# A change to a kernel

A Trainium2 kernel in Tile for eight cores. Each change is traced through the code before it is run; then its result is given, and at the end why.

## The reference

~~~python
import numpy as np
import jax
import jax.numpy as jnp
def _softmax(x, axis=-1):
    return jax.nn.softmax(x, axis=axis)
def _gelu(x):
    return jax.nn.gelu(x, approximate=True)
def _silu(x):
    return jax.nn.silu(x)
def _sigmoid(x):
    return jax.nn.sigmoid(x)
def _layernorm(x, axis=-1, eps=1e-05):
    m = jnp.mean(x, axis=axis, keepdims=True)
    v = jnp.var(x, axis=axis, keepdims=True)
    return (x - m) / jnp.sqrt(v + eps)
def _scatter_add(tgt, idx, src, axis=0):
    return tgt.at[idx].add(src)
def _segment_sum(src, seg, n):
    return jax.ops.segment_sum(src, seg, n)
kernel_name = 'mk_adj_resnorm_d1_adj_r2_5ab0a3'
def setup_float32(seed: int=0):
    np.random.seed(seed)
    _w = jnp.asarray
    def _rec_inputs():
        import jax
        import jax.numpy as jnp
        _gk = jax.random.key(0)
        x = -0.0002928 + 1 * jax.random.normal(jax.random.fold_in(_gk, 1), (8192, 256), jnp.float32)
        _a = jax.random.bernoulli(jax.random.fold_in(_gk, 2), 0.00195312, (8192, 8192))
        _a = jnp.logical_or(_a, jnp.swapaxes(_a, -1, -2))
        _a = jnp.logical_or(_a, jnp.eye(8192, dtype=bool))
        _af = _a.astype(jnp.float32)
        _af = _af * jax.random.uniform(jax.random.fold_in(_gk, 3), (8192, 8192), jnp.float32, 0.05, 1)
        adj = _af
        return (x, adj)
    x, adj = _rec_inputs()
    def _L0_gnn_setup():
        import jax, jax.numpy as jnp
        import numpy as np
        EPS = 1e-08
        key = jax.random.key(0)
        k1, k2, k3, k4 = jax.random.split(key, 4)
        N, IN, OUT = (4096, 256, 256)
        x = jax.random.normal(k1, (N, IN), dtype=jnp.float32)
        adj = jax.random.uniform(k2, (N, N), dtype=jnp.float32)
        W = jax.random.normal(k3, (OUT, IN), dtype=jnp.float32) * (1.0 / np.sqrt(IN))
        b = jax.random.normal(k4, (OUT,), dtype=jnp.float32) * 0.01
        return {'x': x, 'adj': adj, 'W': W, 'b': b}
    _L0_gnn_all = _L0_gnn_setup()
    _L0_gnn_in = {k: v for k, v in _L0_gnn_all.items() if k in ('W', 'b')}
    del _L0_gnn_all
    return {'x': x, 'adj': adj, 'L0_gnn_W': _L0_gnn_in['W'], 'L0_gnn_b': _L0_gnn_in['b']}
def reference_float32(x, adj, L0_gnn_W, L0_gnn_b):
    import jax
    import jax.numpy as jnp
    def _L0_gnn_ref(x, adj, W, b):
        import jax, jax.numpy as jnp
        import numpy as np
        EPS = 1e-08
        deg = adj.sum(axis=1)
        dis = (deg + EPS) ** (-0.5)
        a_norm = dis[:, None] * adj * dis[None, :]
        h = a_norm @ x
        return h @ W.T + b
    x = _layernorm(x + _L0_gnn_ref(x, adj, L0_gnn_W, L0_gnn_b), axis=-1)
    return x
_drawn_inputs = setup_float32
def setup_float32(seed=0):
    import zlib
    import numpy as np
    out = dict(_drawn_inputs(seed))
    spreads = {}
    factors = {'L0_gnn_b': 6.272}
    for name, (base, spread) in spreads.items():
        noise = np.random.default_rng([zlib.crc32(name.encode()), seed]).standard_normal(out[name].shape)
        drawn = base * np.exp(spread * noise) if base else spread * noise
        out[name] = jnp.asarray(drawn.astype(out[name].dtype))
    for name, factor in factors.items():
        out[name] = (out[name] * factor).astype(out[name].dtype)
    return out
def setup_inputs():
    return {k: jnp.asarray(v).astype(jnp.bfloat16) for k, v in setup_float32(0).items()}
def reference(**inputs):
    out = reference_float32(**{k: v.astype(jnp.float32) for k, v in inputs.items()})
    return jax.tree.map(lambda v: v.astype(jnp.bfloat16), out)
~~~

## The kernel

This version passes the check below.

~~~python
from concourse import mybir
import concourse.bass as bass
from concourse.libnrt import PhysicalAddress, get_dma_mask_from_physical, logical_to_physical_core_id
from concourse.masks import make_identity
F32 = mybir.dt.float32
BF16 = mybir.dt.bfloat16
ACT = mybir.ActivationFunctionType
ALU = mybir.AluOpType
ENG = mybir.EngineType
NB = 5
class Op:
    def __init__(self, eng, dur, fn, deps, prio):
        self.eng, self.dur, self.fn, self.deps, self.prio = eng, dur, fn, deps, prio
        self.end = None
class Plan:
    LAT = {"DMA": 1.9, "NET": 0.1, "SP": 0.0}
    def __init__(self):
        self.ops = []
    def op(self, eng, dur, fn, deps=(), prio=5):
        o = Op(eng, dur, fn, [d for d in deps if d is not None], prio)
        self.ops.append(o)
        return o
    def ready(self, o):
        return max([d.end + (0.02 if d.eng == o.eng else self.LAT.get(d.eng, 0.12)) for d in o.deps], default=0.0)
    def run(self):
        free, left = {}, list(self.ops)
        while left:
            best = {}
            for n, o in enumerate(left):
                if any(d.end is None for d in o.deps):
                    continue
                best.setdefault(o.eng, []).append((self.ready(o), o.prio, n, o))
            pick = None
            for eng, cands in best.items():
                t = max(free.get(eng, 0.0), min(c[0] for c in cands))
                c = min((c for c in cands if c[0] <= t), key=lambda c: (c[1], c[2]))
                if pick is None or t < pick[0]:
                    pick = (t, c[3])
            t, o = pick
            o.start, o.end = t, t + o.dur
            free[o.eng] = t if o.eng == "NET" else o.end
            left.remove(o)
            if o.fn is not None:
                o.fn()
def input_shard_spec():
    return {"adj": (("core_a", "core_b", "hbm"), None)}
def kernel(tc, ins, outs):
    nc = tc.nc
    x, adj, W, b = ins["x"], ins["adj"], ins["L0_gnn_W"], ins["L0_gnn_b"]
    out = outs[0]
    pid = nc.sync.partition_id()
    adj_v = adj[:, :].rearrange("(k b r s) (q f) -> k b s q r f", k=8, b=2, r=32, s=2, q=4)
    x_v = x[:, :].rearrange("(q h k b c s) d -> k h b q c (s d)", q=4, h=2, k=8, b=2, c=32, s=2)
    out_k = out[:, :].rearrange("(R k n) d -> k R (n d)", R=8, k=8)
    out_own = out[:, :].rearrange("(R k b r s) d -> R k b s r d", R=8, k=8, b=2, r=32, s=2)
    land = nc.dram_tensor("land", [8192, 256], BF16)
    land_k = land[:, :].rearrange("(R k n) d -> k R (n d)", R=8, k=8)
    land_rows = land[:, :].rearrange("(R k b r s) d -> R k b s r d", R=8, k=8, b=2, r=32, s=2)
    with (
        tc.sbuf_pool(name="const", bufs=1) as const,
        tc.sbuf_pool(name="big", bufs=1) as big,
        tc.sbuf_pool(name="stage", bufs=NB) as stage,
        tc.sbuf_pool(name="small", bufs=2) as small,
        tc.sbuf_pool(name="work", bufs=2) as work,
        tc.psum_pool(name="acc", bufs=1) as accp,
        tc.psum_pool(name="ps", bufs=1) as ps,
        tc.psum_pool(name="po", bufs=2) as po,
    ):
        AT = [big.tile([128, 32, 128, 2], BF16, name=f"AT{k}") for k in range(8)]
        X = [big.tile([128, 2, 2, 512], BF16, name=f"X{k}") for k in range(8)]
        ev = [small.tile([128, 32], F32, name=f"ev{k}", bufs=1) for k in range(8)]
        for k in range(8):
            nc.gpsimd.memset(ev[k][:], 0.0)
        srow = [small.tile([128, 32], F32, name=f"srow{k}", bufs=1) for k in range(8)]
        for k in range(8):
            nc.gpsimd.memset(srow[k][:], 0.0)
        S = [[small.tile([128, 128], F32, name=f"S{i}{e}", bufs=1) for e in range(2)] for i in range(2)]
        for i in range(2):
            for e in range(2):
                nc.gpsimd.memset(S[i][e][:], 0.0)
        mps = ps.tile([128, 512], F32, name="mps")
        bank_of = [(0, 0), (0, 1), (1, 0), (1, 1), (2, 0), (2, 1), (3, 0), (4, 0)]
        last_in = [1, 3, 5, 6, 7]
        banks = [accp.tile([128, 2, 2, 128], F32, name=f"acc{g}") for g in range(5)]
        acc = [banks[g][:, e] for g, e in bank_of]
        mine = [const.tile([128, 256], BF16, name=f"mine{k}") for k in range(8)]
        xown = const.tile([128, 8, 256], BF16, name="xown")
        bias = const.tile([128, 256], BF16, name="bias")
        wsb = const.tile([128, 2, 256], BF16, name="wsb")
        WT = const.tile([128, 2, 256], BF16, name="WT")
        disown = const.tile([128, 8], F32, name="disown")
        def split(ap):
            return ap.rearrange("(q c) f -> q c f", q=4)
        zero = const.tile([128, 512], BF16, name="zero")
        nc.vector.memset(zero[:], 0.0)
        epsd = const.tile([128, 1], F32, name="epsd")
        nc.vector.memset(epsd[:], 1e-8)
        epsl = const.tile([128, 1], F32, name="epsl")
        nc.vector.memset(epsl[:], 1e-5)
        first = const.tile([128, 1], F32, name="first")
        nc.scalar.activation(first[:], epsl[:], ACT.Sqrt)
        ones = const.tile([128, 1], F32, name="ones")
        nc.vector.memset(ones[:], 1.0)
        identb = const.tile([128, 128], BF16, name="identb")
        make_identity(nc, identb[:])
        identf = const.tile([128, 128], F32, name="identf")
        make_identity(nc, identf[:])
        Q = const.tile([128, 32], F32, name="Q")
        nc.vector.tensor_reduce(
            Q[:], identf[:].rearrange("p (q r) -> p r q", q=4), axis=mybir.AxisListType.X, op=ALU.add
        )
        Mq = const.tile([128, 4], F32, name="Mq")
        nc.vector.tensor_reduce(
            Mq[:], identf[:, 0:32].rearrange("p (q e) -> p q e", q=4), axis=mybir.AxisListType.X, op=ALU.add
        )
        Ma = const.tile([128, 8], F32, name="Ma")
        nc.vector.tensor_reduce(
            Ma[:], identf[:, 0:32].rearrange("p (q e) -> p e q", q=4), axis=mybir.AxisListType.X, op=ALU.add
        )
        with tc.collective(
            replica_groups=[list(range(8))], shared_outs=[e[0:32] for e in ev] + [land[:, :]], sems=16
        ) as cc:
            sems = cc.sems
            T = {}
            plan = Plan()
            op = plan.op
            def load_slice(k, a):
                T[k, a] = stage.tile([128, 2048], BF16, name="T")
                nc.sync.dma_start(out=T[k, a][:], in_=adj_v[k, a // 2, a % 2])
            def load_x(k, h, b_):
                nc.sync.dma_start(out=X[k][:, h, b_], in_=x_v[k, h, b_])
            def transpose(k, a):
                nc.vector.transpose(
                    AT[k][:, :, 32 * a : 32 * a + 32, :].rearrange("p m i s -> p m (i s)").bitcast(F32),
                    T[k, a][:].bitcast(F32).rearrange("p (m c) -> p m c", c=32),
                )
            def sum_act(k, a, lo, hi, e):
                junk = work.tile([128, 2048], BF16, name="junk", bufs=1)
                nc.scalar.activation(
                    junk[:, lo:hi], T[k, a][:, lo:hi], ACT.Copy,
                    accum_out=S[k % 2][e][:, a : a + 1],
                )
            def sum_vec(eng, k, a, lo, hi, e):
                eng.tensor_reduce(
                    S[k % 2][e][:, a : a + 1], T[k, a][:, lo:hi], axis=mybir.AxisListType.X, op=ALU.add
                )
            def dr(k):
                return mps[:, 64 + 32 * k : 96 + 32 * k]
            def deg(k):
                for e in range(2):
                    nc.tensor.matmul(dr(k), lhsT=S[k % 2][e][:], rhs=Q[:], start=e == 0, stop=e == 1)
            def power(k):
                nc.scalar.activation(srow[k][0:4, :], dr(k)[0:4, :], ACT.Sqrt, bias=epsd[0:4, :])
            def bcast(k):
                inc = cc.remote_dma_broadcast_einops(
                    ev[k][0:32].rearrange_multi_partition("(R g) f -> R g f", g=4),
                    srow[k][0:4, :],
                    remote_sem=sems[k],
                    repeat="R p f -> S R p f",
                )
                cc.wait_inc(sems[k], inc, acquire=[ev[k][0:32]])
            exs = {}
            def expand(k):
                exs[k] = small.tile([128, 4, 32], F32, name="ex", bufs=2)
                nc.vector.tensor_tensor(
                    exs[k][:],
                    ev[k][:].unsqueeze(1).broadcast_to([128, 4, 32]),
                    Mq[:].unsqueeze(2).broadcast_to([128, 4, 32]),
                    op=ALU.mult,
                )
            def dmat(k):
                nc.tensor.matmul(
                    mps[:, 8 * k : 8 * k + 8], lhsT=exs[k][:].rearrange("p q r -> p (q r)"), rhs=Ma[:],
                    start=True, stop=True,
                )
            def scale(eng, k, h, a):
                v = X[k][:, h, a // 2, 256 * (a % 2) : 256 * (a % 2) + 256]
                d = Dsb[:, k, 4 * h + a : 4 * h + a + 1]
                if eng == "ACT":
                    nc.scalar.activation(v, v, ACT.Copy, scale=d)
                else:
                    nc.vector.tensor_scalar_mul(v, v, d)
            Dsb = const.tile([128, 8, 8], F32, name="Dsb")
            def d_copy(k):
                nc.vector.reciprocal(Dsb[:, k], mps[:, 8 * k : 8 * k + 8])
            def own_expand(k):
                exs["o", k] = small.tile([128, 4, 32], F32, name="exo", bufs=2)
                nc.gpsimd.tensor_tensor(
                    exs["o", k][:],
                    srow[k][:].unsqueeze(1).broadcast_to([128, 4, 32]),
                    Ma[:, 0:4].unsqueeze(2).broadcast_to([128, 4, 32]),
                    op=ALU.mult,
                )
            def own_mat(k):
                nc.tensor.matmul(
                    mps[:, 320 + k : 321 + k], lhsT=exs["o", k][:].rearrange("p q r -> p (q r)"), rhs=ones[:],
                    start=True, stop=True,
                )
            def mm(j, i, h, stop):
                for t in range(4):
                    b_, s = t // 2, t % 2
                    for half in range(2):
                        lo = 256 * s + 128 * half
                        nc.tensor.matmul(
                            acc[i][:, half],
                            lhsT=X[j][:, h, b_, lo : lo + 128],
                            rhs=AT[i][:, 16 * h + 2 * j + b_, :, s],
                            start=False,
                            stop=stop and t == 3 and half == 1,
                        )
            fin = {}
            def f_copy(k):
                hT = fin["h", k] = work.tile([128, 2, 128], BF16, name="hT")
                nc.scalar.copy(hT[:].rearrange("p h r -> p (h r)"), acc[k][:].rearrange("p h r -> p (h r)"))
            def f_mat(k):
                o = fin["o", k] = po.tile([128, 256], F32, name="o")
                for h in range(2):
                    nc.tensor.matmul(
                        o[:], lhsT=fin["h", k][:, h, :], rhs=WT[:, h, :], start=h == 0, stop=h == 1
                    )
            def f_norm(k):
                o = fin["o", k]
                y = work.tile([128, 256], F32, name="y")
                nc.vector.scalar_tensor_tensor(
                    y[:], o[:], disown[:, k : k + 1], xown[:, k, :], op0=ALU.mult, op1=ALU.add
                )
                st = work.tile([128, 6], F32, name="st")
                nc.vector.bn_stats(st[:], y[:])
                mv = work.tile([128, 2], F32, name="mv")
                nc.vector.bn_aggr(mv[:], st[:])
                rs = work.tile([128, 1], F32, name="rs")
                sd = work.tile([128, 1], F32, name="sd")
                nc.scalar.activation(sd[:], mv[:, 1:2], ACT.Sqrt, bias=epsl[:])
                nc.vector.reciprocal(rs[:], sd[:])
                nc.vector.tensor_scalar(
                    mine[k][:], y[:], mv[:, 0:1], rs[:], op0=ALU.subtract, op1=ALU.mult
                )
            def zero_banks():
                for bank in banks:
                    nc.tensor.matmul(
                        bank[:].rearrange("p e h r -> p (e h r)"), lhsT=zero[:, 0:128], rhs=zero[:],
                        start=True, stop=False,
                    )
            def w_transpose(h, t):
                wps = po.tile([128, 128], BF16, name="wps", tag="o")
                nc.tensor.transpose(wps[:], wsb[:, t, 128 * h : 128 * h + 128], identb[:])
                nc.vector.tensor_copy(WT[:, h, 128 * t : 128 * t + 128], wps[:])
            def load_own(a):
                xo = x[:, :].rearrange("(R n) d -> R n d", R=8)[bass.ds(pid, 1)]
                xo = xo.rearrange("o (k b r s) d -> o b s r k d", k=8, b=2, r=32, s=2)
                nc.sync.dma_start(out=xown[32 * a : 32 * a + 32], in_=xo[0, a // 2, a % 2])
            def dma(ns, fn, deps=()):
                return op("DMA", ns, None, [op("SP", 0.57, fn, deps)])
            V, A, P, E = "DVE", "ACT", "POOL", "PE"
            zb = op(E, 2.2, zero_banks, prio=0)
            L, tr, sm, dg, bc, sc, un, oe, om = {}, {}, {}, {}, {}, {}, {}, {}, {}
            done_units = {}
            order = [(k, a) for k in range(8) for a in range(4)]
            for k in range(8):
                for a in range(4):
                    n = 4 * k + a
                    free = []
                    if n >= NB:
                        old = order[n - NB]
                        free = [tr[old]] + sm[old]
                    L[k, a] = dma(1.59, lambda k=k, a=a: load_slice(k, a), free)
                    tr[k, a] = op(V, 1.14, lambda k=k, a=a: transpose(k, a), [L[k, a]], prio=5)
                    gone = [dg[k - 2]] if k >= 2 else []
                    if a < 3:
                        sm[k, a] = [op(A, 1.91, lambda k=k, a=a: sum_act(k, a, 0, 2048, 0), [L[k, a]] + gone, prio=5)]
                    else:
                        sm[k, a] = [
                            op(A, 1.06, lambda k=k, a=a: sum_act(k, a, 0, 1024, 0), [L[k, a]] + gone, prio=0),
                            op(V, 1.14, lambda k=k, a=a: sum_vec(nc.vector, k, a, 1024, 2048, 1), [L[k, a]] + gone, prio=0),
                        ]
                xl = {
                    (h, b_): dma(0.4, lambda k=k, h=h, b_=b_: load_x(k, h, b_)) for h in range(2) for b_ in range(2)
                }
                dg[k] = op(E, 0.3, lambda k=k: deg(k), sum([sm[k, a] for a in range(4)], []) + [zb], prio=0)
                pw = op(A, 0.17, lambda k=k: power(k), [dg[k]], prio=-1)
                bc[k] = op("NET", 1.7, None, [op(P, 0.1, lambda k=k: bcast(k), [pw], prio=-1)])
                oe[k] = op(P, 0.4, lambda k=k: own_expand(k), [pw] + ([om[k - 2]] if k >= 2 else []))
                om[k] = op(E, 0.2, lambda k=k: own_mat(k), [oe[k]], prio=1)
                ex = op(V, 0.2, lambda k=k: expand(k), [bc[k]], prio=-1)
                dm = op(E, 0.2, lambda k=k: dmat(k), [ex], prio=0)
                dcp = op(V, 0.12, lambda k=k: d_copy(k), [dm], prio=-1)
                for h in range(2):
                    for a in range(4):
                        eng, dur = (A, 0.31) if h == 1 and a < 3 else (V, 0.2)
                        sc[k, h, a] = op(
                            eng, dur, lambda eng=eng, k=k, h=h, a=a: scale(eng, k, h, a), [dcp, xl[h, a // 2]], prio=1
                        )
                todo = [(j, k) for j in range(k)] + [(k, i) for i in range(k + 1)]
                for j, i in todo:
                    for h in range(2):
                        late = j >= 6
                        prio = (100 + 10 * i + j) if late else 10 + max(i, j)
                        deps = [sc[j, h, a] for a in range(4)] + [tr[i, a] for a in range(4)]
                        last = j == 7 and h == 1
                        if last:
                            need = [i] if i not in last_in or i > 5 else [i, i - 1]
                            deps += [u for (jj, ii, hh), u in un.items() if ii in need]
                        un[j, i, h] = op(
                            E, 0.53, lambda j=j, i=i, h=h, s=last and i in last_in: mm(j, i, h, s), deps, prio
                        )
            wl = dma(0.4, lambda: nc.sync.dma_start(out=wsb[:], in_=W[:, :].rearrange("(t p) d -> p t d", p=128)))
            bl = dma(0.3, lambda: nc.sync.dma_start(out=bias[:], in_=b[:].partition_broadcast(128)))
            xo = [dma(0.5, lambda a=a: load_own(a)) for a in range(4)]
            xb = [
                op(P, 0.63, lambda k=k: nc.gpsimd.tensor_tensor(xown[:, k, :], xown[:, k, :], bias[:], op=ALU.add),
                   [bl] + xo)
                for k in range(8)
            ]
            wt = None
            for h in range(2):
                for t in range(2):
                    wt = op(E, 0.3, lambda h=h, t=t: w_transpose(h, t), [wl, wt], prio=1)
            ow = op(V, 0.07, lambda: nc.vector.reciprocal(disown[:], mps[:, 320:328]), [om[k] for k in range(8)], prio=0)
            fm = {}
            fn = {}
            for k in range(8):
                g = k | 1 if k < 6 else k
                fc = op(A, 0.3, lambda k=k: f_copy(k), [un[7, g, 1], un[7, k, 1], fm.get(k - 2)], prio=2)
                fm[k] = op(E, 0.27, lambda k=k: f_mat(k), [fc, wt, fn.get(k - 2)], prio=0)
                fn[k] = op(V, 1.25, lambda k=k: f_norm(k), [fm[k], ow, xb[k]], prio=2)
            with tc.manual_schedule():
                plan.run()
            for arm in tc.SwitchCoreId([ENG.Pool, ENG.SP], n=128):
                rank = arm.logical % 8
                if rank:
                    dst = logical_to_physical_core_id(arm.logical - rank, arm.node_id_4)
                    pa = PhysicalAddress.from_phys(dst, node_id=arm.node_id_4)
                    mask = get_dma_mask_from_physical(arm.pa.phys, dst)
                    keep, m = 0, mask
                    while bin(keep).count("1") < 8:
                        low = m & -m
                        keep |= low
                        m ^= low
                    for k in range(8):
                        cc.remote_dma(
                            land_rows[rank, k],
                            mine[k][:],
                            remote_sem=sems[8 + k],
                            pid=pa.pnc,
                            routing_id=pa.rid,
                            dma_engine_mask=keep,
                        )
                else:
                    for k in range(8):
                        for b_ in range(2):
                            nc.sync.dma_start(
                                out=out_own[0, k, b_],
                                in_=mine[k][64 * b_ : 64 * b_ + 64],
                            )
                        cc.wait_inc(sems[8 + k], 7 * 8, acquire=[land_k[k]])
                        nc.sync.dma_start(out=out_k[k, 1:8], in_=land_k[k, 1:8])
~~~

## The check

Each version is built for the chip and then run in the instruction-level simulator with its race detector on. The run must end, and the outputs must be finite and agree with the reference within bounds. A version can fail by a data race, a semaphore race, a deadlock, NaN or inf, wrong values, a read of memory that it has not written, or a refusal by the build. The simulator fills memory that was never written with NaN and refuses most reads of bytes that still belong to an earlier tile. Tile gives a tile its slot at its first write; tiles of one tag take their slots in the order in which the code first writes them, while other ready work may be reordered; a deadlock over slots is found when the kernel is built. The race detector takes semaphore waits and drains, with what follows from them, as order. Queue order serves between TensorE's matmuls and transposes, except in the row-tile case below; on another engine it does not order a compute instruction's write after an earlier compute instruction's read, whatever the distance. It also counts as data races, when nothing orders them, two engines on one PSUM bank and 32-partition quadrant, reads included; two matmuls from different row tiles of one tiling mode into one bank and quadrant; and two Pool instructions in which different Q7 cores both read or both write the same 16 partitions, the cores being counted from each operand's start partition. A wait on an engine's compute instruction covers its earlier compute instructions. Most reads of SBUF or PSUM bytes last written under another tensor's name are refused, padding included.

## Change 1, to the kernel above

~~~diff
--- before.py
+++ after.py
@@ -141,8 +141,11 @@
                     accum_out=S[k % 2][e][:, a : a + 1],
                 )
             def sum_vec(eng, k, a, lo, hi, e):
-                eng.tensor_reduce(
-                    S[k % 2][e][:, a : a + 1], T[k, a][:, lo:hi], axis=mybir.AxisListType.X, op=ALU.add
+                mid = (lo + hi) // 2
+                junk = work.tile([128, 640], BF16, name="junkv", bufs=1)
+                eng.scalar_tensor_tensor(
+                    junk[:, 0 : mid - lo], T[k, a][:, lo:mid], 1.0, T[k, a][:, mid:hi],
+                    op0=ALU.mult, op1=ALU.add, accum_out=S[k % 2][e][:, a : a + 1],
                 )
             def dr(k):
                 return mps[:, 64 + 32 * k : 96 + 32 * k]
@@ -178,6 +181,8 @@
                 d = Dsb[:, k, 4 * h + a : 4 * h + a + 1]
                 if eng == "ACT":
                     nc.scalar.activation(v, v, ACT.Copy, scale=d)
+                elif eng == "POOL":
+                    nc.gpsimd.tensor_scalar_mul(v, v, d)
                 else:
                     nc.vector.tensor_scalar_mul(v, v, d)
             Dsb = const.tile([128, 8, 8], F32, name="Dsb")
@@ -249,8 +254,10 @@
                 xo = x[:, :].rearrange("(R n) d -> R n d", R=8)[bass.ds(pid, 1)]
                 xo = xo.rearrange("o (k b r s) d -> o b s r k d", k=8, b=2, r=32, s=2)
                 nc.sync.dma_start(out=xown[32 * a : 32 * a + 32], in_=xo[0, a // 2, a % 2])
+            issue = []
             def dma(ns, fn, deps=()):
-                return op("DMA", ns, None, [op("SP", 0.57, fn, deps)])
+                issue.append(op("SP", 0.57, fn, list(deps) + issue[-1:]))
+                return op("DMA", ns, None, [issue[-1]])
             V, A, P, E = "DVE", "ACT", "POOL", "PE"
             zb = op(E, 2.2, zero_banks, prio=0)
             L, tr, sm, dg, bc, sc, un, oe, om = {}, {}, {}, {}, {}, {}, {}, {}, {}
@@ -266,12 +273,16 @@
                     L[k, a] = dma(1.59, lambda k=k, a=a: load_slice(k, a), free)
                     tr[k, a] = op(V, 1.14, lambda k=k, a=a: transpose(k, a), [L[k, a]], prio=5)
                     gone = [dg[k - 2]] if k >= 2 else []
-                    if a < 3:
+                    if a < 2:
                         sm[k, a] = [op(A, 1.91, lambda k=k, a=a: sum_act(k, a, 0, 2048, 0), [L[k, a]] + gone, prio=5)]
                     else:
+                        n_act = 1024 if a == 2 else 768
                         sm[k, a] = [
-                            op(A, 1.06, lambda k=k, a=a: sum_act(k, a, 0, 1024, 0), [L[k, a]] + gone, prio=0),
-                            op(V, 1.14, lambda k=k, a=a: sum_vec(nc.vector, k, a, 1024, 2048, 1), [L[k, a]] + gone, prio=0),
+                            op(A, 0.2 + n_act / 1200, lambda k=k, a=a, n=n_act: sum_act(k, a, 0, n, 0),
+                               [L[k, a]] + gone, prio=0),
+                            op(V, 0.08 + (2048 - n_act) / 1920,
+                               lambda k=k, a=a, n=n_act: sum_vec(nc.vector, k, a, n, 2048, 1),
+                               [L[k, a]] + gone, prio=0),
                         ]
                 xl = {
                     (h, b_): dma(0.4, lambda k=k, h=h, b_=b_: load_x(k, h, b_)) for h in range(2) for b_ in range(2)
@@ -286,7 +297,7 @@
                 dcp = op(V, 0.12, lambda k=k: d_copy(k), [dm], prio=-1)
                 for h in range(2):
                     for a in range(4):
-                        eng, dur = (A, 0.31) if h == 1 and a < 3 else (V, 0.2)
+                        eng, dur = {3: (P, 0.4), 4: (A, 0.4), 5: (A, 0.4), 6: (A, 0.4)}.get(4 * h + a, (V, 0.2))
                         sc[k, h, a] = op(
                             eng, dur, lambda eng=eng, k=k, h=h, a=a: scale(eng, k, h, a), [dcp, xl[h, a // 2]], prio=1
                         )
~~~

### Trace

1. The diff, hunk by hunk.
   - Hunk 1: `sum_vec` becomes a `scalar_tensor_tensor` over two halves of a `T` slice. It adds a `work` tile `junkv` [128, 640] BF16 with `bufs=1`, and `accum_out` into `S[k % 2][e][:, a:a+1]`.
   - Hunk 2: `scale` gains a Pool branch, in place on `X[k]`, with scalar `Dsb[:, k, ...]`.
   - Hunk 3: `issue` chains every planned SP load behind the one before it.
   - Hunk 4: slice a = 2 is now also split between ACT and DVE; a = 3 splits at 768.
   - Hunk 5: quarter (h 0, a 3) moves to Pool, and durations change.

2. Shapes in `sum_vec`. For a = 2, `lo, hi` = 1024, 2048, so `mid` = 1536, both inputs are 512 wide and the output is `junk[:, 0:512]`. For a = 3, 768 and 2048 give `mid` = 1408; both inputs and `junk[:, 0:640]` are 640 wide. ACT covers 0:1024 and 0:768. Every element of each slice is therefore summed exactly once.

3. Operand rules. Both tensor inputs lie in the same SBUF tile and start at partition 0. The Trainium skill's VectorE page ties its hang condition to two SBUF inputs starting in different quadrants; here both start in quadrant 0. The scalar is the immediate 1.0. PSUM is not involved. The accumulator target is F32; only the throwaway output is BF16.

4. Does the accumulated number equal the row sum? Op0 multiplies by 1.0 and op1 adds the halves, so each output is a pair sum, and adding them gives the slice sum. Were the accumulator reduction governed by op1, it would still be add. Rounding pair sums to BF16 first would matter little, since about 0.4% of `adj` is nonzero and most pairs hold at most one nonzero. Compute inside the engine is fp32.

5. Which columns of `S` does `deg` read? It uses all 128 columns of both `S[k % 2][0]` and `S[k % 2][1]`. After the change e = 0 receives columns 0 to 3 from ACT and e = 1 receives columns 2 and 3 from DVE. The others hold the zeros from `nc.gpsimd.memset(S[i][e][:], 0.0)`. Column 2 of e = 1 is a new write, made every k, so no value from k−2 survives. Stale reuse is held off by `gone = [dg[k - 2]]`, attached to both halves, and the tile's tracked accesses yield the waits. For k = 0 and 1 the memset is the only predecessor.

6. `junkv` reuse. Sixteen calls, all on DVE, share one slot and nobody reads it. Each call's only accessor is emitted before the next call's first write, so the slot can always be freed. Queue order alone would not be counted as order here; the tile release wait supplies it.

7. Does `junkv` fit? Bytes per partition:
   - `AT` 8 × 16384 = 131072; `X` 8 × 4096 = 32768; `T` 5 × 4096 = 20480; `junk` 4096. Running total: 188416.
   - `mine` 4096, `xown` 4096, `bias` 512, `wsb` 1024, `WT` 1024, `zero` 1024, `identb` 256, `identf` 512, `Q` 128. Total: 201088.
   - `disown`, `epsd`, `epsl`, `first`, `ones`, `Mq`, `Ma` padded to 32 each, 224; `Dsb` 256. Total: 201568.
   - `ev` 1024, `srow` 1024, `S` 2048, `ex` 1024, `exo` 1024. Total: 207712.
   - `hT` 1024, `y` 2048, `st`, `mv`, `rs`, `sd` at two slots of 32 each, 256. Total: 211040.
   - `junkv` 1280. Total: 212320.

   The Trainium skill's SBUF page gives 224 KiB active less 16 KiB of descriptor scratch, which is 212992. The margin is 672 bytes. Any constants the builder keeps for itself are not printed; a few 32-byte ones would still fit.

8. Is the Pool scale legal? `v` is `X[0..7][:, 0, 1, 256:512]`, BF16 in SBUF, and `d` is `Dsb[:, k, 3:4]`, F32 in SBUF. Neither is PSUM. `Dsb` was copied out of `mps` by DVE in `d_copy`, and `dcp` precedes `sc`.

9. Does a Pool neighbour touch the same partitions from another core? The scale starts at partition 0 on all operands, and so do `own_expand`, the `xown` adds and the memsets, so core c keeps partitions 16c to 16c+15. The scalar comes from DVE and `v` from a DMA, which are cross-engine dependencies with semaphores. The other quarters of `X[k]` are disjoint columns.

10. Does Pool now stall something other cores need? `scale(k)` on Pool needs `dmat(k)`, hence all cores' broadcast k. Those broadcasts depend only on earlier items. `bcast(k+1)` may sit behind `scale(k)`, but no core's broadcast k waits for broadcast k+1, so the chain goes forward.

11. Can the SP chain close a cycle? Load n (k, a) waits for the previous issue and for `tr` and both entries of `sm` at n−5. The first trip n = 0 has no wait; n = 5 waits for slice (0, 0); n = 31 waits for slice 26, which is (6, 2), including its new DVE half through `sm[old]`. `sm[6, 2]` needs `dg[4]`, built from slices 16 to 19 and loaded earlier. X loads have no dependencies of their own. `wsb`, `bias` and `xown` loads come last, and no slice load depends on their consumers. `Plan.run` always finds a candidate.

12. Slots of `T` under that order. The tile is made and written inside `load_slice`, called after all accessors of slice n−5 were called, because `free` includes them. Emission order is tag order.

13. Late `W` load and tag "o". The four `wps` tiles pass through two slots, each with its `tensor_copy` emitted in the same function. `f_mat` waits for `wt`, so no `o` tile precedes them. The tag `ex` has no explicit dependency on `dmat(k-2)`; that product has priority 0 on PE and follows `expand(k-2)` at once, two slice groups before `expand(k)`.

14. PSUM accumulation. The `last` dependencies and `zb` are untouched, each `deg` pair stays within one function, and the new order of units cannot pass `need`. The loop lambda binds `n=n_act`, which leaves the outer `n` alone.

15. Weighing. No fault follows from the printed lines. The riskiest new access is the accumulator write into `S[k % 2][1][:, 2:3]`, closed by `gone = [dg[k - 2]]` and by `dg[k]` collecting every `sm[k, a]`. The remaining doubt is the 672-byte space margin, which would show as a build refusal. The forecast is a pass.

Verdict before the run: it passes the check (chance of passing: 83 in 100).

### Result

The version passed the check.

## Why change 1 passed

A near version was refused by the build:

~~~text
ValueError: Not enough space for pool "work" with 9.25 kb per partition, max_allocated=0 in MemoryType.SB. There was 9 kb per partition left
Pool allocated at kernel.py:86
~~~

From that version to this one:

~~~diff
--- before.py
+++ after.py
@@ -143,5 +143,5 @@
             def sum_vec(eng, k, a, lo, hi, e):
                 mid = (lo + hi) // 2
-                junk = work.tile([128, 1024], BF16, name="junkv", bufs=1)
+                junk = work.tile([128, 640], BF16, name="junkv", bufs=1)
                 eng.scalar_tensor_tensor(
                     junk[:, 0 : mid - lo], T[k, a][:, lo:mid], 1.0, T[k, a][:, mid:hi],
~~~

Space in SBUF is where this version could most easily have broken. The new tile `junkv` joins `work`, which per partition holds `junk` 4096 bytes, `hT` two of 512, `y` two of 1024, and `st`, `mv`, `rs`, `sd` at two slots of 32 each: 7424 bytes.

The near version's `[128, 1024]` BF16 tile adds 2048, giving 9472 bytes. That is exactly the refused "9.25 kb", against "9 kb per partition left", 9216 bytes as printed. With `junk = work.tile([128, 640], BF16, name="junkv", bufs=1)` the addition is 1280, the pool is 8704 bytes, and 512 remain.

The smaller tile suffices because of `n_act = 1024 if a == 2 else 768`: the vector parts are 1024 and 1280 wide, so their halves are 512 and 640. The widest write, `junk[:, 0 : mid - lo]`, fills the tile exactly.

The sums stay ordered too. Every `sm[k, a]` part carries `gone`, holding `dg[k - 2]` once `k >= 2`, and `dg[k]` gathers every part before `deg(k)`.

The deciding rule comes from the message: a pool must fit in what its partition has left. The 224 KiB less the descriptor scratch in the Trainium skill's SBUF page gives the order of that limit.

On a chip. No chip run of this version is shown, and a pass in the simulator leaves that open.

The trace in hindsight. Step 7 decided it, by adding up the pools in bytes; step 2 gave the widths that make 640 enough.

One figure there is false: "The margin is 672 bytes". The message's 9 kb left less the pool's 8704 bytes is 512. The tiles outside `work` total 203616, which would leave 9376, so 160 bytes are unaccounted for, likely held outside the printed tiles.

Step 4 rested partly on unprinted behaviour of `accum_out`, and the result settles that the sum is right within the bounds. Step 13 leaned on plan priorities rather than a dependency for tag `ex`; the pass shows this schedule builds and runs. Step 7's doubt about unseen builder constants is also settled.

Two small slips leave the verdict untouched. Step 11 says that a load waits for "both entries of `sm`", but slices with a below 2 have a single entry. Step 8 says that `Dsb` was copied out of `mps`, but `d_copy` writes the reciprocal.

To carry over. When a change adds a scratch tile to a nearly full SBUF, total its pool in bytes with padding and slots, size the tile to the widest slice actually written, and leave room for allocations that are not printed.
